# A change to a kernel

A Trainium2 kernel in raw Bass. Each change is traced through the code before it is run; then its result is given, and at the end why.

## The inputs

The reference program's inputs, by name, type and shape:

~~~text
x: float32 [8, 256, 128]
ctx_1024: float32 [8, 256, 128]
g_xattn: float32 [2]
g_ffn: float32 [2]
L0_xattn_Wq: float32 [128, 128]
L0_xattn_Wk: float32 [128, 128]
L0_xattn_Wv: float32 [128, 128]
L0_xattn_lambda_q1: float32 [4]
L0_xattn_lambda_q2: float32 [4]
L0_xattn_lambda_k1: float32 [4]
L0_xattn_lambda_k2: float32 [4]
L0_ffn_gate_w: float32 [128, 8]
L0_ffn_gate_b: float32 [8]
L0_ffn_w1: float32 [8, 128, 512]
L0_ffn_b1: float32 [8, 512]
L0_ffn_w2: float32 [8, 512, 128]
L0_ffn_b2: float32 [8, 128]
L1_xattn_ln_l_w: float32 [128]
L1_xattn_ln_l_b: float32 [128]
L1_xattn_ln_c_w: float32 [128]
L1_xattn_ln_c_b: float32 [128]
L1_xattn_Wq: float32 [128, 1024]
L1_xattn_Wkv: float32 [128, 2048]
L1_xattn_Wo: float32 [1024, 128]
L1_xattn_bo: float32 [128]
L1_ffn_W_lin: float32 [128, 128]
L1_ffn_b_lin: float32 [128]
L1_ffn_gate_w: float32 [8, 128]
L1_ffn_left: float32 [8, 128, 4]
L1_ffn_right: float32 [8, 4, 128]
~~~

## The kernel

This version passes the check below. Parts that the changes do not touch are left out, as marked.

~~~python
from contextlib import ExitStack
from math import exp
import concourse.bass as bass
from concourse import mybir
F32 = mybir.dt.float32
BF16 = mybir.dt.bfloat16
F16 = mybir.dt.float16
F32R = mybir.dt.float32r
ALU = mybir.AluOpType
ACT = mybir.ActivationFunctionType
AX = mybir.AxisListType
P = 128
BATCH, SEQ, DIM = 8, 256, 128
TILES = BATCH * SEQ // P
TPB = SEQ // P
BANK = 512
TPK = BANK // P
CHUNKS = TILES // TPK
EPS = 1e-5
SUBW, HEADS_A, HEADW_A = 4, 16, 8
ROWT, GROUPS = 4, 8
Q_PARTS = (0, 0, 0, 1, 1, 2)
K_PARTS = (0, 1, 2, 0, 1, 0)
PAIRS = len(Q_PARTS)
KROWS = PAIRS * SUBW
MROWS = 2
SLOTS = 3
VPARTS = 3
VCOLS = VPARTS * HEADW_A + 1
LAMBDA_INIT = 0.8
SCALE_A = SUBW ** -0.5
PRING = 8
LAG = 5
A_TILES = ROWT * GROUPS
B_TILES = 2 * GROUPS
QUARTER = 4
HALF = GROUPS // 2
LOADS = 2 * ROWT + 1
COMBINE_LINKS = 7
COMBINE_AT = 8
EXPERTS, CAP, FF = 8, 80, 512
FCH = FF // P
EROWS = EXPERTS * CAP
ECH = EROWS // P
EHALF = EROWS // 2
def lo_on_vector(b, k):
    if isinstance(b, int) and b == BATCH - 1:
        return k % 2 == 1
    return k % 4 == 3
LO_V = sum(lo_on_vector(0, t) for t in range(B_TILES))
LO_G = B_TILES - LO_V
WIDE, HEADS_B, HEADW_B = 1024, 16, 64
PAIRS_B = HEADS_B // 2
SCALE_B = HEADW_B ** -0.5
CLIP = 11.0
RING_B = 4
LAG_B = 2
HEADC_B = HEADW_B + 1
VMID_B, VLOW_B = HEADC_B, HEADC_B + HEADW_B
VCOLS_B = VLOW_B + HEADW_B
AHEAD_B = 2
JOBS_V = 4
V_AT = 2
RING_QK = 4
JOBS_FIRST = [("qk", 0)] + [("v", j) for j in range(JOBS_V)] + [("qk", 1)]
def jobs_with(m, last):
    jobs = [] if last and m + AHEAD_B >= PAIRS_B else [("qk", (m + AHEAD_B) % PAIRS_B, (m + AHEAD_B) // PAIRS_B)]
    if not last and 0 <= m - V_AT < JOBS_V:
        jobs.append(("v", m - V_AT, 1))
    return jobs
JOBS_B = sum(len(jobs_with(m, False)) for m in range(PAIRS_B))
assert JOBS_B % 2 == 0 and len(JOBS_FIRST) % 2 == 0
def job_count(b, m, last=False):
    return b * JOBS_B + (len(JOBS_FIRST) + sum(len(jobs_with(i, last)) for i in range(m)))
def jobs_for_pair(b, m, last=False):
    if m >= AHEAD_B:
        return job_count(b, m - AHEAD_B, last) + 1
    if isinstance(b, int) and b == 0:
        return JOBS_FIRST.index(("qk", m)) + 1
    return job_count(b - 1, PAIRS_B - AHEAD_B + m) + 1
RANK = 4
ER = EXPERTS * RANK
class Chain:
    def __init__(self, eng, sem):
        self.eng, self.sem, self.n, self.base = eng, sem, 0, 0
    def mark(self, ins):
        ins.then_inc(self.sem, 1)
        self.n += 1
    def follow(self):
        self.eng.wait_ge(self.sem, self.base + self.n)
    def link(self, ins):
        self.mark(ins)
        self.follow()
def batches(eng, step, chain=None, links=0):
    step(0, 0, 0, True, False)
    turns = (BATCH - 2) // SLOTS
    with eng.Fori(0, turns) as i:
        if chain:
            start, chain.base = chain.n, i * (SLOTS * links)
        for j in range(1, SLOTS + 1):
            step(i * SLOTS + j, j % SLOTS, i + j // SLOTS, False, False)
    if chain:
        assert chain.n - start == SLOTS * links
        chain.n, chain.base = start + turns * SLOTS * links, 0
    step(BATCH - 1, (BATCH - 1) % SLOTS, (BATCH - 1) // SLOTS, False, True)
def batch_pairs(eng, step, chain=None, links=0):
    step(0, 0, True, False)
    turns = (BATCH - 2) // 2
    with eng.Fori(0, turns) as i:
        if chain:
            start, chain.base = chain.n, i * (2 * links)
        for j in (1, 2):
            step(i * 2 + j, j % 2, False, False)
    if chain:
        assert chain.n - start == 2 * links
        chain.n, chain.base = start + turns * 2 * links, 0
    step(BATCH - 1, (BATCH - 1) % 2, False, True)
def build(nc, I, out):
    with ExitStack() as ctx:
        def sb(name, shape, dt=F32, scope=ctx):
            return scope.enter_context(nc.sbuf_tensor(name, shape, dt))
        def sem(name):
            return ctx.enter_context(nc.semaphore(name))
        ps = ctx.enter_context(nc.psum_tensor("ps", [P, 8, BANK], F32))
        BANK_A, BANK_B, BANK_O, BANK_M = (0, 1), (2, 4), 6, 7
        ROW_BANKS = (2, 3, 6, 7)
# ... lines 127 to 138 left out
        rstd = sb("rstd", [P, TILES])
        table_in = sb("table_in", [P, 1])
        cT = sb("cT", [P, TILES, P])
        w3 = sb("w3", [P, 3, DIM])
# ... lines 143 to 169 left out
        before = sb("before", [P, P], BF16)
        onesb = sb("onesb", [P, P], BF16)
        onesh = sb("onesh", [P, P], F16)
        attn0, ffn0 = ExitStack(), ExitStack()
        vp = sb("vp", [P, TILES, HEADS_A, VCOLS], BF16, attn0)
        qaug = [sb(f"qaug{i}", [P, GROUPS, SEQ], BF16, attn0) for i in range(SLOTS)]
        kaug = [sb(f"kaug{i}", [P, GROUPS, ROWT, SEQ], BF16, attn0) for i in range(SLOTS)]
        vbuf = [sb(f"vbuf{i}", [P, TPB, HEADS_A, VCOLS], BF16, attn0) for i in range(SLOTS)]
        nmax = [sb(f"nmax{i}", [P, TPB, ROWT, HALF], F32, attn0) for i in range(2)]
        mpart = [sb(f"mpart{i}", [P, TPB, ROWT, MROWS, HALF], BF16, attn0) for i in range(2)]
        mT = [sb(f"mT{i}", [ROWT * MROWS * HALF, SEQ], BF16, attn0) for i in range(2)]
        ov = sb("ov", [P, TPB * ROWT * 4, 2, HEADW_A], F32, attn0)
        rs = sb("rs", [P, TPB * ROWT * 4, 2], F32, attn0)
        early, loop_a = ExitStack(), ExitStack()
        xn = sb("xn", [P, TILES, DIM], F32, early)
        xT = sb("xT", [P, TILES, P], F32, early)
        qk32 = sb("qk32", [P, 2, TILES * P], F32, early)
        parts = sb("parts", [P, 2, 3, TILES * P], BF16, early)
        res = sb("res", [P, 2, BANK], F32, early)
        mfill = sb("mfill", [ROWT * MROWS * GROUPS, 2, BANK], BF16, early)
        v32 = sb("v32", [P, TILES, DIM], F32, early)
        vres = xn
        early.close()
        pexp = [sb(f"pexp{i}", [P, 2, TPB, SEQ], F32, loop_a) for i in range(PRING)]
        plo = [sb(f"plo{i}", [P, 2, TPB, SEQ], F16, loop_a) for i in range(PRING)]
        oraw = [sb(f"oraw{i}", [P, TPB * ROWT, 4, 2 * VCOLS], F32, loop_a) for i in range(SLOTS)]
        loop_a.close()
        attn0.close()
        w1 = sb("w1", [P, EXPERTS, FF], F32, ffn0)
        w2 = sb("w2", [P, EXPERTS * FCH, DIM], F32, ffn0)
        xn1 = sb("xn1", [P, TILES, DIM], F32, ffn0)
        xT1 = sb("xT1", [P, TILES, P], F32, ffn0)
        lg = sb("lg", [P, TILES, EXPERTS], F32, ffn0)
        ne = sb("ne", [P, TILES, EXPERTS], F32, ffn0)
        t16 = sb("t16", [P, TILES], F32, ffn0)
        gprob = sb("gprob", [P, TILES], F32, ffn0)
        mask = sb("mask", [P, EXPERTS, TILES], BF16, ffn0)
        upto = sb("upto", [P, EXPERTS, TILES], F32, ffn0)
        prior = sb("prior", [P, EXPERTS, TILES], BF16, ffn0)
        over = sb("over", [P, EXPERTS, TILES], F32, ffn0)
        place = sb("place", [P, TILES], F32, ffn0)
        onehot = [sb(f"onehot{i}", [P, EROWS], F32R, ffn0) for i in range(4)]
        diag = sb("diag", [P, TILES, P], F16, ffn0)
        place_row = sb("place_row", [P, TILES * P], F16, ffn0)
        onehotT = sb("onehotT", [P, ECH, TILES * P], BF16, ffn0)
        tokT = sb("tokT", [P, EROWS], F32, ffn0)
        xn1_high = sb("xn1_high", [P, TILES, DIM], F32R, ffn0)
        dispatch = ExitStack()
        xn1_low = sb("xn1_low", [P, TILES, DIM], F32R, dispatch)
        dispatch.close()
        hidden = sb("hidden", [P, EXPERTS * FCH, CAP], F32, ffn0)
        yT = sb("yT", [P, EROWS], F32, ffn0)
        yrow = sb("yrow", [P, ECH, P], F32, ffn0)
        ypart = sb("ypart", [P, 3, ECH, P], BF16, ffn0)
        yres = sb("yres", [P, ECH, P], F32, ffn0)
        ffn0.close()
        attn1 = ExitStack()
        xn2 = sb("xn2", [P, TILES, DIM], F32, attn1)
        latT = sb("latT", [P, TILES, P], F32, attn1)
        tok_b = [sb(f"tok_b{i}", [P, 2, SEQ], F32, attn1) for i in range(2)]
        tok_parts = [[sb(f"tok_parts{i}_{p}", [P, 2, SEQ], F32R, attn1) for p in range(2)] for i in range(2)]
        q_parts = [[sb(f"q_parts{i}_{p}", [P, 2, SEQ], F32R, attn1) for p in range(2)] for i in range(RING_QK)]
        k_parts = [[sb(f"k_parts{i}_{p}", [P, SEQ], F32R, attn1) for p in range(2)] for i in range(RING_QK)]
        v1 = [sb(f"v1_{i}", [P, TPB, HEADS_B, VCOLS_B], BF16, attn1) for i in range(2)]
        v1res = [sb(f"v1res{i}", [P, BANK], F32, attn1) for i in range(2)]
        pclip = [sb(f"pclip{i}", [P, TPB, 2, SEQ], F32, attn1) for i in range(RING_B)]
        pclo = [sb(f"pclo{i}", [P, TPB, 2, SEQ], F16, attn1) for i in range(RING_B)]
        rsum = [sb(f"rsum{i}", [P, TPB * 2], F32, attn1) for i in range(2)]
        on = [sb(f"on{i}", [P, TPB, 2, HEADW_B], F32, attn1) for i in range(2)]
        oT = [sb(f"oT{i}", [P, PAIRS_B, SEQ], F32, attn1) for i in range(2)]
        ysum = sb("ysum", [P, TPB, DIM], F32, attn1)
        wq_parts = [sb(f"wq_parts{p}", [P, WIDE], F32R, attn1) for p in range(2)]
        wkv_parts = [sb(f"wkv_parts{p}", [P, 2 * WIDE], F32R, attn1) for p in range(2)]
        attn1.close()
        ffn1 = ExitStack()
        xn3 = sb("xn3", [P, TILES, DIM], F32, ffn1)
        xT3 = sb("xT3", [P, TILES, P], F32, ffn1)
        lt = sb("lt", [P, TILES, EXPERTS + ER], F32, ffn1)
        sc = sb("sc", [P, TILES, EXPERTS], F32, ffn1)
        rest = sb("rest", [P, TILES, EXPERTS], F32, ffn1)
        cand = sb("cand", [P, TILES, EXPERTS], F32, ffn1)
        best = sb("best", [P, 2, TILES, EXPERTS], F32, ffn1)
        u16 = sb("u16", [P, TILES], F32, ffn1)
        tw = sb("tw", [P, TILES, ER], F32, ffn1)
        twT = sb("twT", [P, CHUNKS * P], F32, ffn1)
        base = sb("base", [P, TILES, DIM], F32, ffn1)
        ffn1.close()
        qk_dram = nc.dram_tensor("qk_dram", [2, ROWT, (KROWS + MROWS) * GROUPS, TILES * P], BF16).ap()
        ld_x, ld_c, ld_w, ld_small = sem("ld_x"), sem("ld_c"), sem("ld_w"), sem("ld_small")
        out_stored = sem("out_stored")
        dve_self, act_self, pool_self = sem("dve_self"), sem("act_self"), sem("pool_self")
        consts_ready = sem("consts_ready")
        var_ready, std_ready, xn_ready = sem("var_ready"), sem("std_ready"), sem("xn_ready")
        job_full, job_out = sem("job_full"), sem("job_out")
        qk_split = sem("qk_split")
        qk_first, qk_rest = sem("qk_first"), sem("qk_rest")
        fill_ready, slot_clear = sem("fill_ready"), sem("slot_clear")
        v_cast, v_split = sem("v_cast"), sem("v_split")
        lam_sum, lam_exp, coef_ready = sem("lam_sum"), sem("lam_exp"), sem("coef_ready")
        aug_loaded = [sem(f"aug_loaded{i}") for i in range(SLOTS)]
        m_loaded = [[sem(f"m_loaded{i}_{h}") for h in range(2)] for i in range(SLOTS)]
        a_full, a_used = sem("a_full"), sem("a_used")
        b_full, exp_done = sem("b_full"), sem("exp_done")
        lo_pool, lo_dve = sem("lo_pool"), sem("lo_dve")
        pv_done, o_saved = sem("pv_done"), sem("o_saved")
        m_split, m_turned, m_copied = sem("m_split"), sem("m_turned"), sem("m_copied")
        ld_ffn, ld_experts = sem("ld_ffn"), sem("ld_experts")
        ctx_var, ctx_std, cx_normed = sem("ctx_var"), sem("ctx_std"), sem("cx_normed")
        x1_ready, xn1_split = sem("x1_ready"), sem("xn1_split")
        ffn_consts = sem("ffn_consts")
        bT_full, bT_out = sem("bT_full"), sem("bT_out")
        xT_full, xT_out = sem("xT_full"), sem("xT_out")
        logits_full, logits_max, logits_exp = sem("logits_full"), sem("logits_max"), sem("logits_exp")
        mask_ready, rank_full = sem("mask_ready"), sem("rank_full")
        place_ready, diag_ready = sem("place_ready"), sem("diag_ready")
        onehot_ready, onehot_used = sem("onehot_ready"), sem("onehot_used")
        row_full, row_out, onehotT_ready = sem("row_full"), sem("row_out"), sem("onehotT_ready")
        tok_full, tok_out = sem("tok_full"), sem("tok_out")
        h_full, h_biased, h_ready = sem("h_full"), sem("h_biased"), sem("h_ready")
        y_full, y_biased, yrow_full, yrow_out, y_split = sem("y_full"), sem("y_biased"), sem("yrow_full"), sem("yrow_out"), sem("y_split")
        moe_full, moe_used = sem("moe_full"), sem("moe_used")
        ld_l1 = sem("ld_l1")
        ones1_ready = sem("ones1_ready")
        ctxT_full, ctxT_out = sem("ctxT_full"), sem("ctxT_out")
        batch_loaded = [sem(f"batch_loaded{i}") for i in range(2)]
        weights_split, tok_high, tok_split = sem("weights_split"), sem("tok_high"), sem("tok_split")
        proj_full, proj_high, proj_used = sem("proj_full"), sem("proj_high"), sem("proj_used")
        v1_mid, v1_split = sem("v1_mid"), sem("v1_split")
        s_full, s_exp, s_clip, s_low = sem("s_full"), sem("s_exp"), sem("s_clip"), sem("s_low")
        o_full, o_norm, oT_full, oT_out = sem("o_full"), sem("o_norm"), sem("oT_full"), sem("oT_out")
        out_full, out_used = sem("out_full"), sem("out_used")
        ld_f1, right_clear = sem("ld_f1"), sem("right_clear")
        w1T_full, w1T_out = sem("w1T_full"), sem("w1T_out")
        lt_full, lt_out = sem("lt_full"), sem("lt_out")
        sc_shifted, sc_exp, tw_ready = sem("sc_shifted"), sem("sc_exp"), sem("tw_ready")
        twT_full, twT_out = sem("twT_full"), sem("twT_out")
        base_full, base_out, base_added = sem("base_full"), sem("base_out"), sem("base_added")
        lin_full, lin_used = sem("lin_full"), sem("lin_used")
        block = ctx.enter_context(nc.Block())
        JOBS = [("w", 0)] + [(what, c) for c in range(CHUNKS) for what in ("cT", "xT", "q", "k", "v")]
        job_at = {job: n for n, job in enumerate(JOBS)}
        def hi_of(k):
            return pexp[k % PRING][:].bitcast(BF16).rearrange("p r n (t two) -> p r n t two", two=2)[:, :, :, :, 1]
        def clip_hi_of(m):
            return pclip[m % RING_B][:].bitcast(BF16).rearrange("p n r (t two) -> p n r t two", two=2)[:, :, :, :, 1]
        def proj_bank(n):
            return ps[:, (5, 7)[n % 2], :]
        def qk_pieces(n, pair):
            bank, slot = proj_bank(n), pair % RING_QK
            rows = [slice(HEADW_B * r, HEADW_B * (r + 1)) for r in range(2)]
            return [([q[rows[r], r, :] for q in q_parts[slot]], bank[rows[r], 0:SEQ]) for r in range(2)] + \
                   [([k[:] for k in k_parts[slot]], bank[:, SEQ:2 * SEQ])]
        def v_piece(par, j, at):
            t, half = divmod(j, 2)
            return v1[par][:, t, 8 * half:8 * half + 8, at:at + HEADW_B]
        def first_tokens(src):
            return src[:, 0:TPB, :].rearrange("p t n -> p (t n)")
        def by_head(bank):
            return bank.rearrange("p (h d) -> p h d", d=HEADW_B)
        def head_bank(k):
            return BANK_B[k % 2]
        @block.sync
        def _(sp):
            tok = lambda ap: ap.rearrange("b (t p) d -> p (b t) d", p=P)
            for c in range(CHUNKS):
                sp.dma_start(x[:, TPK * c:TPK * c + TPK, :], tok(I["x"])[:, TPK * c:TPK * c + TPK, :]).then_inc(ld_x, 16)
            for k, n in enumerate(("Wq", "Wk", "Wv")):
                sp.dma_start(w3[:, k, :], I["L0_xattn_" + n]).then_inc(ld_w, 16)
            sp.dma_start(cx[:], tok(I["ctx_1024"])).then_inc(ld_c, 16)
            for k, n in enumerate(("lambda_q1", "lambda_k1", "lambda_q2", "lambda_k2")):
                sp.dma_start(lam_in[:, k, :], I["L0_xattn_" + n].partition_broadcast(P)).then_inc(ld_small, 16)
            for k, n in enumerate(("g_xattn", "g_ffn")):
                sp.dma_start(gates[:, 2 * k:2 * k + 2], I[n].partition_broadcast(P)).then_inc(ld_small, 16)
            sp.dma_start(gate_w[:], I["L0_ffn_gate_w"]).then_inc(ld_ffn, 16)
            sp.dma_start(gate_b[:], I["L0_ffn_gate_b"].partition_broadcast(P)).then_inc(ld_ffn, 16)
            sp.dma_start(b1_in[:], I["L0_ffn_b1"].rearrange("e (c f) -> (e c) f", f=P)).then_inc(ld_ffn, 16)
            sp.dma_start(b2_in[:], I["L0_ffn_b2"]).then_inc(ld_ffn, 16)
            sp.dma_start(wq1[:], I["L1_xattn_Wq"]).then_inc(ld_l1, 16)
            sp.dma_start(wkv1[:], I["L1_xattn_Wkv"]).then_inc(ld_l1, 16)
            sp.dma_start(wo1[:], I["L1_xattn_Wo"].rearrange("(m p) d -> p m d", p=P)).then_inc(ld_l1, 16)
            for k, n in enumerate(("ln_l_w", "ln_l_b", "ln_c_w", "ln_c_b")):
                sp.dma_start(lnf[:, k:k + 1], I["L1_xattn_" + n].rearrange("(d o) -> d o", o=1)).then_inc(ld_l1, 16)
            sp.dma_start(bo1[:], I["L1_xattn_bo"].partition_broadcast(P)).then_inc(ld_l1, 16)
            sp.dma_start(wl_in[:], I["L1_ffn_W_lin"]).then_inc(ld_f1, 16)
            sp.dma_start(gw_in[:], I["L1_ffn_gate_w"]).then_inc(ld_f1, 16)
            sp.dma_start(gl[:, EXPERTS:].rearrange("p (e r) -> p e r", r=RANK),
                         I["L1_ffn_left"].rearrange("e d r -> d e r")).then_inc(ld_f1, 16)
            sp.wait_ge(right_clear, 1)
            for t in range(TPK):
                sp.dma_start(right[ER * t:ER * (t + 1), t, :], I["L1_ffn_right"].rearrange("e r o -> (e r) o")).then_inc(ld_f1, 16)
            sp.dma_start(blin[:], I["L1_ffn_b_lin"].partition_broadcast(P)).then_inc(ld_f1, 16)
            sp.wait_ge(fill_ready, 1)
            def store_fill(c, stored):
                for side in range(2):
                    sp.dma_start(qk_dram[side, :, KROWS * GROUPS:, BANK * c:BANK * c + BANK], mfill[:, side, :]).then_inc(stored, 16)
            store_fill(0, qk_first)
            def store_parts(cols, done, stored):
                for side, which in enumerate((Q_PARTS, K_PARTS)):
                    sp.wait_ge(qk_split, 2 * done - 1 + side)
                    for pair, part in enumerate(which):
                        rows = slice(pair * SUBW * GROUPS, (pair + 1) * SUBW * GROUPS)
                        sp.dma_start(qk_dram[side, :, rows, cols], parts[:, side, part, cols]).then_inc(stored, 16)
            store_parts(slice(0, BANK), 1, qk_first)
            sp.wait_ge(qk_first, 16 * 2 * (PAIRS + 1))
            sp.wait_ge(v_split, 1)
            def load_batch(b, s):
                for r in range(ROWT):
                    row = P // ROWT * r
                    for side, dst in enumerate((qaug[s][row:row + KROWS + MROWS, :, :],
                                                kaug[s][row:row + KROWS + MROWS, :, r, :])):
                        sp.dma_start(dst, qk_dram[side, r, :, bass.ds(b * SEQ, SEQ)].rearrange(
                            "(c g) t -> c g t", g=GROUPS)).then_inc(aug_loaded[s], 16)
                sp.dma_start(vbuf[s][:], vp[:, bass.ds(b * TPB, TPB), :, :]).then_inc(aug_loaded[s], 16)
            def m_rows(b, s, half):
                sp.wait_ge(m_copied, b * 2 + half + 1)
                for r in range(ROWT):
                    row = P // ROWT * r + KROWS
                    sp.dma_start(qaug[s][row:row + MROWS, HALF * half:HALF * half + HALF, :],
                                 mT[half][r * MROWS * HALF:(r + 1) * MROWS * HALF, :]).then_inc(m_loaded[s][half], 16)
            assert 2 * SEQ == BANK
            for b in range(2):
                sp.wait_ge(slot_clear, b + 1)
                load_batch(b, b)
            for c in range(1, CHUNKS):
                store_fill(c, qk_rest)
            store_parts(slice(BANK, TILES * P), CHUNKS, qk_rest)
            m_rows(0, 0, 0)
            m_rows(0, 0, 1)
            sp.wait_ge(qk_rest, 16 * 2 * (PAIRS + CHUNKS - 1))
            sp.wait_ge(v_split, CHUNKS)
            sp.wait_ge(slot_clear, SLOTS)
            load_batch(2, 2)
# ... lines 402 to 413 left out
            def load_tokens(b, par):
                for side, src in enumerate((latT, cT)):
                    sp.dma_start(tok_b[par][:, side, :].rearrange("p (t n) -> p t n", n=P),
                                 src[:, bass.ds(b * TPB, TPB), :]).then_inc(batch_loaded[par], 16)
# ... lines 418 to 429 left out
        def _(pool):
            c = Chain(pool, pool_self)
            nc.gpsimd.memset(table_in[:], 1.0)
            c.link(nc.gpsimd.memset(ident[:], 0.0))
            c.link(nc.gpsimd.affine_select(out=ident[:], in_=ident[:], compare_op=ALU.not_equal, fill=1.0, base=0,
# ... lines 435 to 444 left out
            for n in range(CHUNKS):
# ... lines 446 to 451 left out
                c.link(nc.gpsimd.tensor_copy(vpart[1], heads(vres)))
                nc.gpsimd.tensor_tensor(vpart[2], heads(vres), vpart[1], ALU.subtract).then_inc(v_split, 1)
            nc.gpsimd.iota(iota_e[:], [[0, TILES], [1, EXPERTS]], base=0, channel_multiplier=0, allow_small_or_imprecise_dtypes=True)
            nc.gpsimd.iota(place0[:], [[CAP, EXPERTS], [0, TILES]], base=0, channel_multiplier=0, allow_small_or_imprecise_dtypes=True)
# ... lines 456 to 463 left out
            def step(b, s, turn, first, last):
                for k in range(B_TILES):
                    if not lo_on_vector(b, k):
                        pool.wait_ge(exp_done, b * B_TILES + k + 1)
                        nc.gpsimd.tensor_tensor(plo[k % PRING][:], pexp[k % PRING][:], hi_of(k), ALU.subtract).then_inc(lo_pool, 1)
# ... lines 469 to 488 left out
            def split_v(b, par, j):
                pool.wait_ge(v1_mid, b * JOBS_V + (j + 1))
                nc.gpsimd.tensor_tensor(v_piece(par, j, VLOW_B), by_head(v1res[j % 2][:]), v_piece(par, j, VMID_B),
                                        ALU.subtract).then_inc(v1_split, 1)
            for j in range(JOBS_V):
                split_v(0, 0, j)
            def step(b, par, first, last):
                for m in range(PAIRS_B):
                    pool.wait_ge(s_clip, b * PAIRS_B + (m + 1))
                    nc.gpsimd.tensor_tensor(pclo[m % RING_B][:], pclip[m % RING_B][:], clip_hi_of(m), ALU.subtract).then_inc(s_low, 1)
                    for what, j, ahead in jobs_with(m, last):
                        if what == "v":
                            split_v(b + ahead, 1 - par, j)
# ... lines 502 to 511 left out
        def _(pe):
# ... lines 513 to 540 left out
            def score_a(b, s, a):
                g, r = a // ROWT, a % ROWT
                if not (isinstance(b, int) and b * A_TILES + a < 2):
                    pe.wait_ge(a_used, b * A_TILES + (a - 1))
                for t in range(TPB):
                    mm = nc.tensor.matmul(ps[:, BANK_A[a % 2], SEQ * t:SEQ * t + SEQ],
                                          qaug[s][:, g, P * t:P * t + P], kaug[s][:, g, r, :],
                                          start=True, stop=True)
                mm.then_inc(a_full, 1)
            def turn_max(b, half):
                pe.wait_ge(m_split, b * 2 + half + 1)
                if not (isinstance(b, int) and b * 2 + half < 1):
                    pe.wait_ge(m_copied, b * 2 + half)
                for t in range(TPB):
                    mm = nc.tensor.transpose(
                        ps[0:ROWT * MROWS * HALF, BANK_M, 0:SEQ // 2].bitcast(BF16)[:, P * t:P * t + P],
                        mpart[half][:, t, :, :, :], identb[:])
                mm.then_inc(m_turned, 1)
# ... lines 559 to 596 left out
            def turn_x(src, n):
                for i in range(CHUNKS):
                    pe.wait_ge(xn_ready, CHUNKS * n + i + 1)
                    for t in range(TPK):
                        mm = nc.tensor.transpose(ps[:, i, P * t:P * t + P], src[:, TPK * i + t, :], ident[:])
                    mm.then_inc(xT_full, 1)
# ... lines 603 to 653 left out
            for n in range(CHUNKS):
                nc.tensor.matmul(ps[:, ROW_BANKS[n], :], onesh[:], diag[:, TPK * n:TPK * n + TPK, :], start=True, stop=True).then_inc(row_full, 1)
            pe.wait_ge(tok_out, 1)
            pe.wait_ge(ld_experts, 16 * 2)
            for e in range(EXPERTS):
# ... lines 659 to 717 left out
            def scores(b, m, last):
                pe.wait_ge(proj_used, jobs_for_pair(b, m, last))
                if not (isinstance(b, int) and b * PAIRS_B + m < 2):
                    pe.wait_ge(s_exp, b * PAIRS_B + (m - 1))
                slot = m % RING_QK
                for t in range(TPB):
                    for i, (a, c) in enumerate(((0, 0), (0, 1), (1, 0))):
                        mm = nc.tensor.matmul(ps[:, 2 * (m % 2) + t, :], k_parts[slot][a][:, P * t:P * t + P],
                                              q_parts[slot][c][:], start=i == 0, stop=i == 2)
                mm.then_inc(s_full, 1)
# ... lines 728 to 737 left out
                        for nt in range(TPB):
                            high, low = clip_hi_of(m)[:, nt, r, P * t:P * t + P], pclo[m % RING_B][:, nt, r, P * t:P * t + P]
                            nc.tensor.matmul(whole, high, v[:, nt, 0:HEADC_B], start=nt == 0, stop=False)
                            nc.tensor.matmul(width, high, v[:, nt, VMID_B:VLOW_B], start=False, stop=False)
                            nc.tensor.matmul(width, high, v[:, nt, VLOW_B:VCOLS_B], start=False, stop=False)
                            nc.tensor.matmul(width, low, v[:, nt, VMID_B:VLOW_B], start=False, stop=False)
                            mm = nc.tensor.matmul(whole, low, v[:, nt, 0:HEADC_B], start=False, stop=nt == TPB - 1)
                mm.then_inc(o_full, 1)
            def turn_o(b, par, m):
                pe.wait_ge(o_norm, b * PAIRS_B + (m + 1))
                if not (isinstance(b, int) and b * PAIRS_B + m < 1):
                    pe.wait_ge(oT_out, b * PAIRS_B + m)
                if m == 0 and not (isinstance(b, int) and b == 0):
                    pe.wait_ge(out_used, b)
                for t in range(TPB):
                    mm = nc.tensor.transpose(ps[:, 6, P * t:P * t + P],
                                             on[m % 2][:, t, :, :].rearrange("p r d -> p (r d)"), ident[:])
                mm.then_inc(oT_full, 1)
            def output(b, par):
                pe.wait_ge(oT_out, (b + 1) * PAIRS_B)
                for t in range(TPB):
                    for m in range(PAIRS_B):
                        mm = nc.tensor.matmul(ps[:, 6, P * t:P * t + P], oT[par][:, m, P * t:P * t + P], wo1[:, m, :],
                                              start=m == 0, stop=m == PAIRS_B - 1)
                mm.then_inc(out_full, 1)
            pe.wait_ge(weights_split, 1)
            pe.wait_ge(tok_split, 1)
            for n, (what, j) in enumerate(JOBS_FIRST):
                project(n, n, what, j, 0, 0)
            def earlier(do, b, par, m, lag, first):
                if m >= lag:
                    do(b, par, m - lag)
                elif not first:
                    do(b - 1, 1 - par, PAIRS_B - lag + m)
            def step(b, par, first, last):
                n = 0
                for m in range(PAIRS_B):
                    scores(b, m, last)
                    for what, j, ahead in jobs_with(m, last):
                        if what == "v" and j == 0:
                            pe.wait_ge(tok_split, b + 2)
                        project(job_count(b, 0, last) + n, n, what, j, b + ahead, par if ahead == 0 else 1 - par)
                        n += 1
                        if what == "qk":
                            if m == LAG_B + 1 and not first:
                                output(b - 1, 1 - par)
                            earlier(apply_v, b, par, m, LAG_B, first)
                    if not jobs_with(m, last):
                        earlier(apply_v, b, par, m, LAG_B, first)
                    earlier(turn_o, b, par, m, LAG_B + 1, first)
            batch_pairs(pe, step)
            last_b, par = BATCH - 1, (BATCH - 1) % 2
            for m in range(LAG_B + 1):
                if m < LAG_B:
                    apply_v(last_b, par, PAIRS_B - LAG_B + m)
                turn_o(last_b, par, PAIRS_B - LAG_B - 1 + m)
            output(last_b, par)
            pe.wait_ge(ld_f1, 16 * (4 + TPK))
            pe.wait_ge(out_used, BATCH)
            nc.tensor.transpose(ps[:, 4, 0:P], wl_in[:], ident[:])
            nc.tensor.transpose(ps[:, 4, P:P + EXPERTS], gw_in[:], ident[0:EXPERTS, 0:EXPERTS]).then_inc(w1T_full, 1)
            turn_x(xn3, 3)
            pe.wait_ge(w1T_out, 1)
            pe.wait_ge(xT_out, 3 * CHUNKS)
            for t in range(TILES):
                mm = nc.tensor.matmul(ps[:, 5 + t // 8, (EXPERTS + ER) * (t % 8):(EXPERTS + ER) * (t % 8 + 1)], xT3[:, t, :], gl[:],
                                      start=True, stop=True)
            mm.then_inc(lt_full, 1)
            for n in range(CHUNKS):
                for t in range(TPK):
                    bank = ps[:, n, P * t:P * t + P]
                    mm = nc.tensor.matmul(bank, xT3[:, TPK * n + t, :], wlT[:], start=True, stop=True)
                mm.then_inc(base_full, 1)
            pe.wait_ge(tw_ready, 1)
            for n in range(CHUNKS):
                mm = nc.tensor.transpose(ps[:, 4, P * n:P * n + P], tw[:, TPK * n:TPK * n + TPK, :].rearrange("p t n -> p (t n)"), ident[:])
            mm.then_inc(twT_full, 1)
            pe.wait_ge(base_out, CHUNKS)
            pe.wait_ge(twT_out, 1)
            for n in range(CHUNKS):
                nc.tensor.matmul(ps[:, n, :], twT[:, P * n:P * n + P], right[:], start=True, stop=True).then_inc(lin_full, 1)
        @block.scalar
        def _(act):
            c = Chain(act, act_self)
            def job(what, n):
                act.wait_ge(job_full, job_at[(what, n)] + 1)
                return ps[:, job_at[(what, n)] % 8, :]
            def root(n, twice=False):
                act.wait_ge(var_ready, n + 1)
                if twice:
                    root_of = nc.scalar.activation(std[:], mv[:, :, 1], ACT.Sqrt, bias=eps[:, 1:2], scale=1 + EPS)
                else:
                    root_of = nc.scalar.activation(std[:], mv[:, :, 1], ACT.Sqrt, bias=eps[:, 0:1])
                root_of.then_inc(std_ready, 1)
            def load_table(func):
                nc.scalar.activation(table_in[:], table_in[:], func)
            root(0)
            src = job("w", 0)
            for k in range(2):
                nc.scalar.activation(w3T[:, k, :].rearrange("p (r d g) -> p r g d", r=ROWT, g=GROUPS),
                                     src[:, P * k:P * k + P].rearrange("p (r g d) -> p r g d", r=ROWT, g=GROUPS), ACT.Copy)
            nc.scalar.activation(w3T[:, 2, :], src[:, 2 * P:3 * P], ACT.Copy).then_inc(job_out, 1)
            for what, n in JOBS[1:]:
                tiles, cols = slice(TPK * n, TPK * n + TPK), slice(BANK * n, BANK * n + BANK)
                dst = {"xT": xT[:, tiles, :], "cT": cT[:, tiles, :], "v": v32[:, tiles, :],
                       "q": qk32[:, 0, cols], "k": qk32[:, 1, cols]}[what]
                nc.scalar.activation(dst, job(what, n), ACT.Copy).then_inc(job_out, 1)
            act.wait_ge(lam_sum, 1)
            nc.scalar.activation(tg[:], gates[:], ACT.Tanh)
            nc.scalar.activation(lam_e[:], lam_s[:], ACT.Exp).then_inc(lam_exp, 1)
            def copy_max(b, half):
                act.wait_ge(m_turned, b * 2 + half + 1)
                nc.scalar.activation(mT[half][:], ps[0:ROWT * MROWS * HALF, BANK_M, 0:SEQ // 2].bitcast(BF16), ACT.Copy).then_inc(m_copied, 1)
            def save_o(b, s, q):
                act.wait_ge(pv_done, b * B_TILES + (q + 1) * QUARTER)
                nc.scalar.activation(oraw[s][:, :, q, :],
                                     ps[:, BANK_O, 0:TPB * ROWT * 2 * VCOLS].rearrange("p (a c) -> p a c", c=2 * VCOLS),
                                     ACT.Copy).then_inc(o_saved, 1)
            def step(b, s, turn, first, last):
                for k in range(B_TILES):
                    act.wait_ge(b_full, b * B_TILES + (k + 1))
                    if not (isinstance(b, int) and b * B_TILES + k < PRING):
                        act.wait_ge(pv_done, b * B_TILES + (k + 1 - PRING))
                    bank = head_bank(k)
                    nc.scalar.activation(pexp[k % PRING][:], ps[:, bank:bank + 2, :].rearrange("p r (n t) -> p r n t", n=TPB),
                                         ACT.Exp, scale=SCALE_A).then_inc(exp_done, 1)
                    if k == 1 and not first:
                        copy_max(b, 1)
                    if k == B_TILES // 2 + 2 and not last:
                        copy_max(b + 1, 0)
                    if k % QUARTER == 0:
                        q = k // QUARTER - 2
                        if q >= 0:
                            save_o(b, s, q)
                        elif not first:
                            save_o(b - 1, (s - 1) % SLOTS, q + 4)
            act.wait_ge(qk_first, 16 * 2 * (PAIRS + 1))
            act.wait_ge(qk_rest, 16 * 2 * (PAIRS + CHUNKS - 1))
            act.wait_ge(v_split, CHUNKS)
            copy_max(0, 0)
            copy_max(0, 1)
            batches(act, step)
            save_o(BATCH - 1, (BATCH - 1) % SLOTS, 2)
            save_o(BATCH - 1, (BATCH - 1) % SLOTS, 3)
            load_table(ACT.Sqrt)
            act.wait_ge(bT_full, 1)
            nc.scalar.activation(b1T[:], ps[:, 4, 0:EXPERTS * FCH], ACT.Copy)
            nc.scalar.activation(b2T[:], ps[:, 4, EXPERTS * FCH:EXPERTS * FCH + EXPERTS], ACT.Copy).then_inc(bT_out, 1)
            root(1)
            for n in range(CHUNKS):
                act.wait_ge(xT_full, n + 1)
                nc.scalar.activation(xT1[:, TPK * n:TPK * n + TPK, :], ps[:, n, :], ACT.Copy).then_inc(xT_out, 1)
            act.wait_ge(ctx_var, 1)
            nc.scalar.activation(std_c[:], mv_c[:, :, 1], ACT.Sqrt, bias=eps[:, 0:1]).then_inc(ctx_std, 1)
            load_table(ACT.Exp)
            act.wait_ge(logits_max, 1)
            nc.scalar.activation(lg[:], lg[:], ACT.Exp).then_inc(logits_exp, 1)
            act.wait_ge(onehot_used, TILES)
            for half in range(2):
                last = nc.scalar.activation(tokT[:, EHALF * half:EHALF * half + EHALF], ps[:, 4 + half, 0:EHALF], ACT.Copy)
            last.then_inc(tok_out, 1)
            for n in range(CHUNKS):
                act.wait_ge(row_full, n + 1)
                nc.scalar.activation(place_row[:, BANK * n:BANK * n + BANK], ps[:, ROW_BANKS[n], :], ACT.Copy).then_inc(row_out, 1)
            for e in range(EXPERTS):
                act.wait_ge(h_biased, e + 1)
                nc.scalar.activation(hidden[:, FCH * e:FCH * e + FCH, :], hidden[:, FCH * e:FCH * e + FCH, :],
                                     ACT.Gelu_apprx_tanh).then_inc(h_ready, 1)
            act.wait_ge(yrow_full, 1)
            nc.scalar.activation(yrow[:, 0:4, :], ps[:, 4, :], ACT.Copy)
            nc.scalar.activation(yrow[:, 4:ECH, :], ps[:, 5, 0:P], ACT.Copy).then_inc(yrow_out, 1)
            act.wait_ge(ld_l1, 16 * 8)
            for n in range(CHUNKS):
                act.wait_ge(ctxT_full, n + 1)
                nc.scalar.activation(cT[:, TPK * n:TPK * n + TPK, :], ps[:, 4 + n, :], ACT.Identity,
                                     bias=lnf[:, 3:4], scale=lnf[:, 2:3]).then_inc(ctxT_out, 1)
            load_table(ACT.Sqrt)
            act.wait_ge(ld_l1, 16 * 8)
            root(2, twice=True)
            for n in range(CHUNKS):
                act.wait_ge(xT_full, CHUNKS + n + 1)
                nc.scalar.activation(latT[:, TPK * n:TPK * n + TPK, :], ps[:, n, :], ACT.Identity,
                                     bias=lnf[:, 1:2], scale=lnf[:, 0:1]).then_inc(xT_out, 1)
            def split_tokens(b, par):
                if isinstance(b, int) and b == 0:
                    act.wait_ge(xT_out, CHUNKS + 1)
                    act.wait_ge(ctxT_out, 1)
                    for side, src in enumerate((latT, cT)):
                        last = nc.scalar.activation(tok_parts[par][0][:, side, :], first_tokens(src), ACT.Copy)
                    last.then_inc(tok_high, 1)
                    return
                act.wait_ge(batch_loaded[par], (b - par) * 16 + par * 32)
                nc.scalar.activation(tok_parts[par][0][:], tok_b[par][:], ACT.Copy).then_inc(tok_high, 1)
            def copy_proj(count, n, what, j, par):
                act.wait_ge(proj_full, count + 1)
                if what == "qk":
                    for dst, src in qk_pieces(n, j):
                        last = nc.scalar.activation(dst[0], src, ACT.Copy)
                else:
                    last = nc.scalar.activation(v_piece(par, j, 0), by_head(proj_bank(n)), ACT.Copy)
                last.then_inc(proj_high, 1)
            def copy_oT(b, par, m):
                act.wait_ge(oT_full, b * PAIRS_B + (m + 1))
                nc.scalar.activation(oT[par][:, m, :], ps[:, 6, 0:SEQ], ACT.Copy).then_inc(oT_out, 1)
            act.wait_ge(ones1_ready, 1)
            split_tokens(0, 0)
            for n, (what, j) in enumerate(JOBS_FIRST):
                copy_proj(n, n, what, j, 0)
            def step(b, par, first, last):
                n = 0
                for m in range(PAIRS_B):
                    act.wait_ge(s_full, b * PAIRS_B + (m + 1))
                    if not (isinstance(b, int) and b * PAIRS_B + m < RING_B):
                        act.wait_ge(o_full, b * PAIRS_B + (m + 1 - RING_B))
                    nc.scalar.activation(pclip[m % RING_B][:], ps[:, 2 * (m % 2):2 * (m % 2) + 2, :].rearrange("p n (r t) -> p n r t", r=2),
                                         ACT.Exp, scale=SCALE_B).then_inc(s_exp, 1)
                    if m == 1 and not last:
                        split_tokens(b + 1, 1 - par)
                    for what, j, ahead in jobs_with(m, last):
                        copy_proj(job_count(b, 0, last) + n, n, what, j, 1 - par)
                        n += 1
                    if m >= LAG_B + 1:
                        copy_oT(b, par, m - LAG_B - 1)
                    elif not first:
                        copy_oT(b - 1, 1 - par, PAIRS_B - LAG_B - 1 + m)
            batch_pairs(act, step)
            for m in range(PAIRS_B - LAG_B - 1, PAIRS_B):
                copy_oT(BATCH - 1, (BATCH - 1) % 2, m)
            load_table(ACT.Sqrt)
            act.wait_ge(w1T_full, 1)
            nc.scalar.activation(wlT[:], ps[:, 4, 0:P], ACT.Copy)
            nc.scalar.activation(gl[:, 0:EXPERTS], ps[:, 4, P:P + EXPERTS], ACT.Copy).then_inc(w1T_out, 1)
            root(3)
            for n in range(CHUNKS):
                act.wait_ge(xT_full, 2 * CHUNKS + n + 1)
                nc.scalar.activation(xT3[:, TPK * n:TPK * n + TPK, :], ps[:, n, :], ACT.Copy).then_inc(xT_out, 1)
            load_table(ACT.Exp)
            act.wait_ge(sc_shifted, 1)
            nc.scalar.activation(sc[:], sc[:], ACT.Exp).then_inc(sc_exp, 1)
            for n in range(CHUNKS):
                act.wait_ge(base_full, n + 1)
                nc.scalar.activation(base[:, TPK * n:TPK * n + TPK, :], ps[:, n, :], ACT.Copy, scale=tg[:, 3:4]).then_inc(base_out, 1)
            act.wait_ge(twT_full, 1)
            nc.scalar.activation(twT[:], ps[:, 4, :], ACT.Copy).then_inc(twT_out, 1)
        @block.vector
        def _(dve):
            c = Chain(dve, dve_self)
            nc.vector.memset(eps[:, 0:1], EPS)
            nc.vector.memset(eps[:, 1:2], EPS * EPS)
            def stats(src, tiles=range(TILES)):
                for t in tiles:
                    last = nc.vector.bn_stats(stat[:, t, :], src[:, t, :])
                return last
            def variances(last):
                c.link(last)
                for t in range(TILES):
                    last = nc.vector.bn_aggr(mv[:, t, :], stat[:, t, :])
                last.then_inc(var_ready, 1)
            def norm(n, src, dst):
                dve.wait_ge(std_ready, n + 1)
                c.link(nc.vector.reciprocal(rstd[:], std[:]))
                for t in range(TILES):
                    last = nc.vector.tensor_scalar(dst[:, t, :], src[:, t, :], mv[:, t, 0:1], rstd[:, t:t + 1], ALU.subtract, ALU.mult)
                    if t % TPK == TPK - 1:
                        last.then_inc(xn_ready, 1)
# ... lines 1003 to 1006 left out
            c.link(nc.vector.tensor_tensor(lam_pr[:], lam_in[:, 0:4:2, :], lam_in[:, 1:4:2, :], ALU.mult))
            nc.vector.tensor_reduce(lam_s[:], lam_pr[:], AX.X, ALU.add).then_inc(lam_sum, 1)
            for n in range(CHUNKS):
                cols = slice(BANK * n, BANK * n + BANK)
                for side, what in enumerate("qk"):
# ... lines 1012 to 1016 left out
                    nc.vector.tensor_tensor(parts[:, side, 2, cols], r, parts[:, side, 1, cols], ALU.subtract).then_inc(qk_split, 1)
            dve.wait_ge(lam_exp, 1)
            c.link(nc.vector.tensor_tensor(lam[:], lam_e[:, 0:1], lam_e[:, 1:2], ALU.subtract))
            c.link(nc.vector.tensor_scalar(lam[:], lam[:], LAMBDA_INIT, -1.0, ALU.add, ALU.mult))
            nc.vector.tensor_copy(coef[:, 0:1], tg[:, 0:1])
            c.link(nc.vector.tensor_tensor(coef[:, 1:2], lam[:], tg[:, 0:1], ALU.mult))
            def max_a(b, a):
                g, r = a // ROWT, a % ROWT
                dve.wait_ge(a_full, b * A_TILES + (a + 1))
                nc.vector.tensor_reduce(nmax[g // HALF][:, :, r, g % HALF],
                                        ps[:, BANK_A[a % 2], :].rearrange("p (t n) -> p t n", t=TPB),
                                        AX.X, ALU.max, negate=True).then_inc(a_used, 1)
            def split_max(b, half):
                dve.wait_ge(a_used, b * A_TILES + (half + 1) * (A_TILES // 2))
                whole = nmax[half][:].rearrange("p t r g -> p (t r) g")
                part = mpart[half][:].rearrange("p t r m g -> p (t r) m g")
                c.link(nc.vector.tensor_copy(part[:, :, 0, :], whole))
                nc.vector.tensor_tensor(part[:, :, 1, :], whole, part[:, :, 0, :], ALU.subtract).then_inc(m_split, 1)
            def combine(b, s, n):
# ... lines 1036 to 1040 left out
                if n == 0:
                    dve.wait_ge(o_saved, b * 4 + 4)
                c.follow()
                if n == 0:
                    c.mark(nc.vector.tensor_tensor(o, part[1], part[2], ALU.add))
                if n == 1:
                    c.mark(nc.vector.tensor_tensor(o, o, part[0], ALU.add))
                if n == 2:
                    c.mark(nc.vector.reciprocal(r, raw[:, :, VCOLS - 1]))
                if n == 3:
                    c.mark(nc.vector.tensor_tensor(rs[:], rs[:], coef[:].unsqueeze(1).broadcast_to([P, TPB * ROWT * 4, 2]), ALU.mult))
                if n == 4:
                    c.mark(nc.vector.tensor_tensor(o, o, r.unsqueeze(2).broadcast_to([P, TPB * ROWT * 8, HEADW_A]), ALU.mult))
                if n == 5:
                    c.mark(nc.vector.tensor_tensor(ov[:, :, 0, :], ov[:, :, 0, :], ov[:, :, 1, :], ALU.add))
                if n == 6:
                    c.mark(nc.vector.tensor_tensor(xb, xb, ov[:, :, 0, :], ALU.add))
            for a in range(A_TILES):
                max_a(0, a)
# ... lines 1060 to 1062 left out
            def step(b, s, turn, first, last):
                for k in range(B_TILES):
# ... lines 1065 to 1081 left out
                    if last and k == B_TILES - 1:
                        c.follow()
                        for t in range(TILES):
                            var = nc.vector.bn_aggr(mv_c[:, t, :], stat_c[:, t, :])
# ... lines 1086 to 1165 left out
            def split_tokens(b, par):
                dve.wait_ge(tok_high, b + 1)
                if isinstance(b, int) and b == 0:
                    for side, src in enumerate((latT, cT)):
                        last = nc.vector.tensor_tensor(tok_parts[par][1][:, side, :], first_tokens(src), tok_parts[par][0][:, side, :], ALU.subtract)
                    last.then_inc(tok_split, 1)
                    return
                nc.vector.tensor_tensor(tok_parts[par][1][:], tok_b[par][:], tok_parts[par][0][:], ALU.subtract).then_inc(tok_split, 1)
# ... lines 1174 to 1186 left out
            def norm_o(b, m):
                dve.wait_ge(o_full, b * PAIRS_B + (m + 1))
                src = ps[:, 4, 0:2 * TPB * HEADC_B].rearrange("p (a c) -> p a c", c=HEADC_B)
                c.link(nc.vector.reciprocal(rsum[m % 2][:], src[:, :, HEADW_B]))
                nc.vector.tensor_tensor(on[m % 2][:].rearrange("p t r d -> p (t r) d"), src[:, :, 0:HEADW_B],
                                        rsum[m % 2][:].unsqueeze(2).broadcast_to([P, 2 * TPB, HEADW_B]),
                                        ALU.mult).then_inc(o_norm, 1)
            def add_output(b):
                dve.wait_ge(out_full, b + 1)
                c.link(nc.vector.tensor_tensor(ysum[:], ps[:, 6, 0:SEQ].rearrange("p (t d) -> p t d", t=TPB),
                                               bo1[:].unsqueeze(1).broadcast_to([P, TPB, DIM]), ALU.add))
                xb = x[:, bass.ds(b * TPB, TPB), :]
                nc.vector.scalar_tensor_tensor(xb, ysum[:], tg[:, 1:2], xb, ALU.mult, ALU.add).then_inc(out_used, 1)
# ... lines 1200 to 1203 left out
            def tail(b, par, m, first):
                if m == LAG_B + 1 and not first:
                    add_output(b - 1)
                if m >= LAG_B:
                    norm_o(b, m - LAG_B)
                elif not first:
                    norm_o(b - 1, PAIRS_B - LAG_B + m)
# ... lines 1211 to 1231 left out
            norm(3, x, xn3)
            dve.wait_ge(lt_full, 1)
            for half in range(2):
                last = nc.vector.tensor_copy(lt[:, 8 * half:8 * half + 8, :],
# ... lines 1236 to 1265 left out
INPUTS = ['x', 'ctx_1024', 'g_xattn', 'g_ffn', 'L0_xattn_Wq', 'L0_xattn_Wk', 'L0_xattn_Wv', 'L0_xattn_lambda_q1',
# ... lines 1267 to 1270 left out
def kernel(**inputs):
# ... lines 1272 to 1276 left out
    for name in INPUTS:
        a = np.ascontiguousarray(inputs[name])
        arrays["in_" + name] = a
        args[name] = nc.dram_tensor("in_" + name, a.shape, mybir.dt.from_np(a.dtype), kind="ExternalInput").ap()
    out = nc.dram_tensor("out", (BATCH, SEQ, DIM), F32, kind="ExternalOutput").ap()
# ... lines 1282 to 1285 left out
~~~

## The check

Each version is built for the chip and then run in the instruction-level simulator with its race detector on. The run must end, and the outputs must be finite and agree with the reference within bounds. A version can fail by a data race, a semaphore race, a deadlock, NaN or inf, wrong values, a read of memory that it has not written, or a refusal by the build. The simulator fills memory that was never written with NaN and refuses most reads of bytes that still belong to an earlier tile.

## Change 1, to the kernel above

~~~diff
--- before.py
+++ after.py
@@ -892,6 +892,7 @@
             load_table(ACT.Exp)
             act.wait_ge(logits_max, 1)
             nc.scalar.activation(lg[:], lg[:], ACT.Exp).then_inc(logits_exp, 1)
+            load_table(ACT.Gelu_apprx_tanh)
             act.wait_ge(onehot_used, TILES)
             for half in range(2):
                 last = nc.scalar.activation(tokT[:, EHALF * half:EHALF * half + EHALF], ps[:, 4 + half, 0:EHALF], ACT.Copy)
~~~

### Trace

1. The diff has one hunk. In the scalar block, after the `lg` exponential that increments `logits_exp`, it adds `load_table(ACT.Gelu_apprx_tanh)`. That expands to `nc.scalar.activation(table_in[:], table_in[:], func)`: an in-place activation over `table_in`, [128, 1] F32 in SBUF. It touches no PSUM bank, no semaphore and no new name.

2. Who writes `table_in` before this read? The gpsimd block runs `nc.gpsimd.memset(table_in[:], 1.0)`, first in its stream and with no increment. Is it ordered before the scalar reads? The first scalar user is `load_table(ACT.Sqrt)` after `batches(act, step)`. By then scalar has waited `v_split` to reach `CHUNKS` = 4. The last of those increments comes from a gpsimd subtract, issued after `c.link` calls that wait on `pool_self` for later gpsimd instructions. Each Q7 core serves its share in program order, and an instruction completes only when all eight cores are done, so the memset is finished when a later gpsimd instruction completes. The new call sits later still, so the ordering edge that serves the Sqrt and Exp loads serves it too.

3. Does the new in-place write race with an earlier or later scalar access of `table_in`? The calls in order are Sqrt, Exp, the new Gelu, Sqrt, Sqrt and Exp, all on scalar. The previous call, `load_table(ACT.Exp)`, is followed by `act.wait_ge(logits_max, 1)` and the `lg` activation. No semaphore is attached to any of these calls, so a read of `table_in` follows a write of it on the same engine with only program order between them. The Trainium skill's page on VectorE measures a same-engine read-after-write as unsafe without a semaphore or an intervening operation, and names a scalar accumulator output feeding the next scale. Here one intervening activation, on `lg`, stands between the Exp load and the new one. Are there existing pairs that are as close?
   - First Sqrt to Exp: many activations lie between (b1T, b2T, root, xT1, std_c).
   - New Gelu to the next `load_table(ACT.Sqrt)`: tokT copies, place_row copies, eight Gelus and cT copies lie between.
   - Final Sqrt to Exp: `wlT`, `gl`, `root(3)` and four copies lie between.
   The new pair is the closest, with one activation and one wait.

4. Does anything order that closest pair further? Scalar passes `logits_max` = 1 only when vector has published the shifted logits. Those come from logits matmuls, which need `xT1`, copied by scalar with `xT_out` before the Exp load. Thus `logits_max` need not follow completion of the Exp load. A detector demanding a semaphore edge would find the older pairs ordered through waits but this one perhaps not. Scalar's queue is strict FIFO, and element-by-element in-place use of the same [128, 1] address is in order. The `lg` activation also reads bytes vector wrote, and lies wholly between the two calls.

5. Could the value matter? `table_in` starts at 1.0. Old order: sqrt(1) = 1, exp(1) = 2.718, sqrt = 1.649, sqrt = 1.284, exp = 3.61. With the new step: gelu(2.718) is about 2.71, sqrt 1.646, sqrt 1.283, exp 3.61. All are finite and positive, so no NaN comes from a square root. The printed lines never read `table_in` for a result.

6. Does the new table upset later functions? After it come Copy on `tokT` and `place_row`; the skill states that copy appears in every set. The first real Gelu follows on `hidden`. Then Copy on `yrow`, Identity on `cT`, and `load_table(ACT.Sqrt)`. No Exp lies between the new call and the next load, and table loads are placed before activations that need them. The `lg` Exp precedes the new call in a FIFO queue.

7. Could the insertion delay or deadlock anything? It waits on nothing and increments nothing. `logits_exp` is already attached to the preceding activation, so vector proceeds; `onehot_used` = `TILES` = 16 is produced by other engines. No count shifts.

8. Is the operand legal? Input and output are F32 SBUF [128, 1], unit step, with an immediate scale and no printed bias operand, like the other calls. `ACT.Gelu_apprx_tanh` is the enum already used for `hidden`.

9. Weighing: the riskiest access is the new read of `table_in` one activation after the Exp load wrote it. Its closure is FIFO order on scalar plus the `lg` activation between, which is weaker than a semaphore; a same-engine race report is the leftover risk. Values, tables, counts and legality all close. The forecast is a pass, with a data race as the alternative.

Verdict before the run: it passes the check (chance of passing: 77 in 100).

### Result

The version failed with a data race.

~~~text
RaceCondition: Single-core race (core 0)
READ(table_in) without proper synchronization with prior op WRITE(table_in) which is Activation instruction #212, but this READ is only synchronized with Activation instructions through #210.
Prior Instruction I-7253 : ACT Activation out=[dt.float32@table_in_set:[[1, 128], [1, 1]]] in=[dt.float32@table_in_set:[[1, 128], [1, 1]], 0, 1, 0] func=ActivationFunctionType.Exp 
Current Instruction I-7256 : ACT Activation out=[dt.float32@table_in_set:[[1, 128], [1, 1]]] in=[dt.float32@table_in_set:[[1, 128], [1, 1]], 0, 1, 0] func=ActivationFunctionType.Gelu_apprx_tanh 
~~~

## Trying a fix

Step 4 found this fault: the prior WRITE(table_in), I-7253, Activation #212, is the Exp load, and the READ, I-7256, is the added Gelu load, synchronized only through #210. The repair must supply completion of #212 before that read; act_self is free for it.

~~~diff
--- before.py
+++ after.py
@@ -831,5 +831,5 @@
                 root_of.then_inc(std_ready, 1)
             def load_table(func):
-                nc.scalar.activation(table_in[:], table_in[:], func)
+                return nc.scalar.activation(table_in[:], table_in[:], func)
             root(0)
             src = job("w", 0)
@@ -890,7 +890,8 @@
             act.wait_ge(ctx_var, 1)
             nc.scalar.activation(std_c[:], mv_c[:, :, 1], ACT.Sqrt, bias=eps[:, 0:1]).then_inc(ctx_std, 1)
-            load_table(ACT.Exp)
+            c.mark(load_table(ACT.Exp))
             act.wait_ge(logits_max, 1)
             nc.scalar.activation(lg[:], lg[:], ACT.Exp).then_inc(logits_exp, 1)
+            c.follow()
             load_table(ACT.Gelu_apprx_tanh)
             act.wait_ge(onehot_used, TILES)
~~~

The Exp load raises act_self to 1 on completion, and scalar waits for 1 before the Gelu load, which covers #212 for both its read and its write. The printed scalar block uses its chain nowhere else, so the count starts at 0 and no deadlock can follow. The next Sqrt load comes after yrow_full, which rests on h_ready increments issued after the Gelu load. The leftover risk is a left-out user of act_self or a second hidden report. Chance of passing: 94 in 100.

The patched version passed the check.

The pass confirms that completion of the Exp load, carried by `act_self`, is the order that the check lacked; the patched version was not run on a chip. The patch cures the fault and keeps the Gelu load ahead of `onehot_used`. The forecast's link from `yrow_full` to `h_ready` rests on left-out lines. The other `load_table` calls still carry no increment and lean on later handoffs.

## Why change 1 failed

The deciding rule is the race detector's, as its message applies it: program order on one engine does not order a read after a write there; a wait or an explicit drain must carry the order. Before the change, the read of each load after the first was covered by later waits that rested on scalar increments issued after the earlier load. Between the Exp load and the next Sqrt load, for instance, scalar increments `logits_exp` and `tok_out`, PE waits for `tok_out` before the experts, and scalar then waits for `yrow_full`, which likely follows on PE; its increment is in left-out lines.

Harm on a chip is unsettled. Strict FIFO is a queue rule, and the stale cases that the Trainium skill's page "VectorE: DVE Perf Modes" reports are of consecutive operations; one intervening DVE operation removed the DVE case. Here the `lg` activation intervenes, on ScalarE. No printed line uses `table_in` for a result, so outputs would likely survive a stale read.

The trace in hindsight. Step 4 had the fault in hand: "`logits_max` need not follow completion of the Exp load". It then closed on "Scalar's queue is strict FIFO", and step 9 repeated that with the `lg` activation between. FIFO was taken to mean completed writes, and one intervening activation was taken to be enough for the detector; neither was checked. The printed code offered the means: `load_table` has no `then_inc`, and the scalar block's `Chain` on `act_self`, the helper for same-engine waits, is created there and used nowhere in the failing version's printed scalar lines. The patched version uses it and passes.

Step 3 leaned on the Trainium skill's VectorE page further than it reaches: the intervening operation was measured for DVE, and the ScalarE accumulator case is a consecutive read. Its sentence that a read of `table_in` follows a write "with only program order between them" is also too broad: it holds for the new pair, while the older pairs have waits between them that supply the order.

Step 2 inferred the memset's finish from a later gpsimd completion. The skill's GPSIMD page says that each core finishes its share of one instruction before it starts the next, which supports this, but the chain through left-out lines was not fully visible. Neither run reported a fault there.

To carry over. When an added instruction reads a buffer that an earlier instruction on the same engine wrote, look before the read for an explicit drain, or for a semaphore wait that rests on the completion of that write or of a later compute instruction on that engine; FIFO issue and an unrelated wait between them did not satisfy the race detector.
